# A change to a kernel

A Trainium2 kernel in raw Bass. Each change is traced through the code before it is run; then its result is given, and at the end why.

## The inputs

From the reference program:

~~~python
kernel_name = 'mk_adaln_d1_jaxref_r4_9c84b6'
~~~

The reference program's inputs, by name, type and shape:

~~~text
L0_attn_X: float32 [4, 512, 512]
L0_attn_W_in: float32 [1536, 512]
L0_attn_b_in: float32 [1536]
L0_attn_W_out: float32 [512, 512]
L0_attn_b_out: float32 [512]
L0_ffn_gate_w: float32 [64, 512]
L0_ffn_gu_w: float32 [64, 256, 512]
L0_ffn_dp_w: float32 [64, 512, 128]
L0_ffn_sh_gate_w: float32 [128, 512]
L0_ffn_sh_up_w: float32 [128, 512]
L0_ffn_sh_down_w: float32 [512, 128]
L0_ffn_sh_gate1_w: float32 [1, 512]
L0_c: float32 [4, 512]
L0_wmod: float32 [512, 3072]
~~~

## The kernel

This version passes the check below. Parts that the changes do not touch are left out, as marked.

~~~python
from contextlib import ExitStack
import numpy as np
import concourse.bass as bass
from concourse import mybir
ALU = mybir.AluOpType
ACT = mybir.ActivationFunctionType
F32 = mybir.dt.float32
BF16 = mybir.dt.bfloat16
I32 = mybir.dt.int32
U32 = mybir.dt.uint32
P = 128
BATCH = 4
SEQ = 512
D = 512
KC = D // P
TPB = SEQ // P
TOKENS = BATCH * SEQ
TILES = TOKENS // P
ROT = D // 2
HALF = ROT // 2
EXPERTS = 64
TOPK = 8
INNER = 128
EV = EXPERTS + 1
GU = 2 * INNER
WROW = KC * GU + D
WSLOTS = 4
SLOT_COLS = TOKENS // P
PAIRS = TOKENS * TOPK
XW = D + EXPERTS
EXPERT_TILES = TOKENS * TOPK // P + EXPERTS
PLAN = EXPERT_TILES + 8
ROUND = 8
AHEAD = 7
YBUFS = 4
# ... lines 36 to 47 stand in the diff
ROOT_GUESS = 1.8348545e-20
C_ID, C_TRI, C_TRI65, C_FLAT = 0, 128, 256, 256 + EV
CONSTS = C_FLAT + PLAN
# ... lines 51 to 56 stand in the diff
    def mark(self, ins):
        ins.then_inc(self.sem, 1)
        self.n += 1
        return self.start + self.n
def build(nc, x_in, w_in, b_col, b_row, w_out, b_out, gates, experts, c_t, w_mod, tables, rope_rows,
          rope_cols, out):
    slots = nc.dram_tensor("slot_table", [P * EXPERTS * SLOT_COLS, 1], I32)
    h2_rows = nc.dram_tensor("h2_rows", [TOKENS, XW], F32)
    y_rows = nc.dram_tensor("y_rows", [PAIRS, D], F32)
    h2t_kept = nc.dram_tensor("h2t_kept", [P, KC * SEQ], F32)
    mod_rows = nc.dram_tensor("mod_rows", [BATCH, NMOD * D], F32)
    ctx = ExitStack()
    with ctx:
        def sb(name, shape, dt=F32):
            return ctx.enter_context(nc.sbuf_tensor(name, shape, dt))
        def sem(name):
            return ctx.enter_context(nc.semaphore(name))
        x = sb("x", [P, TILES * D])
        front = sb("front", [P, KC * NMOD * D])
        region = [front[:, i * KC * D:(i + 1) * KC * D] for i in range(NMOD)]
# ... lines 77 to 87 left out
        wqkv = sb("wqkv", [P, KC * 3 * D])
        win = wqkv[:, :].rearrange("p (k e) -> p k e", k=KC)
# ... lines 90 to 105 left out
        ident = const[:, C_ID:C_ID + P]
# ... lines 107 to 111 left out
        pair = sb("pair", [P, TILES, TOPK], I32)
        first_row = sb("first_row", [P, EXPERTS], I32)
# ... lines 114 to 119 left out
        mean_var = sb("mean_var", [P, TILES, 2])
        rstd = sb("rstd", [P, TILES])
        shift = sb("shift", [P, TILES])
        std = sb("std", [P, TILES])
# ... lines 124 to 135 left out
        replaced = sb("replaced", [P, TPB, EXPERTS])
        mask = sb("mask", [P, TPB, EV], BF16)
        seen = sb("seen", [P, TPB + 1, EV], BF16)
        etop = sb("etop", [P, TPB, EXPERTS])
        wtok = sb("wtok", [P, TPB, EXPERTS])
# ... lines 141 to 144 left out
        gate_sh = sb("gate_sh", [P, TILES])
        rank_i = sb("rank_i", [P, TPB, EXPERTS], I32)
        rank_c = sb("rank_c", [P, TPB, EXPERTS], I32)
        key = sb("key", [P, TPB, EXPERTS])
        ktop = sb("ktop", [P, TILES, TOPK])
        spot = sb("spot", [P, TPB, TOPK], I32)
        spot_p = sb("spot_p", [P, TPB, TOPK], I32)
        spot_c = sb("spot_c", [P, TPB, TOPK], I32)
        place = [sb(f"place{i}", [P, TPB, TOPK], I32) for i in range(2)]
        arow = region[5][:, 0:D]
        count_f = sb("count_f", [EV, 1])
        count_i = sb("count_i", [EV, 1], I32)
        tiles_i = sb("tiles_i", [EV, 1], I32)
        tiles_f = sb("tiles_f", [EV, 1])
        col_step = sb("col_step", [EV, 1])
        cum = sb("cum", [EV, 1])
        past = sb("past", [EV, PLAN])
        plan_f = sb("plan_f", [1, 2, PLAN])
        plan = sb("plan", [1, 2, PLAN], I32)
        cum_i = sb("cum_i", [1, EV], I32)
        rounds_f = sb("rounds_f", [1, 1])
        rounds_i = sb("rounds_i", [1, 1], I32)
        xg = [front[:, i * XW:(i + 1) * XW] for i in range(ROUND)]
        gid = sb("gid", [P, ROUND], I32)
        sid = sb("sid", [P, ROUND], I32)
        wgt = sb("wgt", [P, ROUND])
# ... lines 171 to 181 stand in the diff
                 + [qcos[:, :], qsin[:, :], shared_act[:, :], shared_inter[:, :]]
                 + [shared_w[:, i * D:(i + 1) * D] for i in range(3)] + [region[5][:, i * D:(i + 1) * D] for i in (2, 3)])
        early = [early[k * TILES:(k + 1) * TILES] for k in range(EARLY)]
        assert all(len(e) == TILES for e in early)
        modr = [h2[0:BATCH, 0:3, :], h2T[0:BATCH, 0:3, :]]
        bout_r = h2[0:BATCH, 3, :]
# ... lines 188 to 194 stand in the diff
        s_cT = sem("s_cT")
        s_small = sem("s_small")
        s_wmod_part = [sem(f"s_wmod0_{k}") for k in range(KC)]
        s_wmod = [sem(f"s_wmod{i}") for i in range(NMOD)]
        s_x0 = sem("s_x0")
        s_x1 = sem("s_x1")
        s_xrest = sem("s_xrest")
        s_win = [sem("s_win_q"), sem("s_win_k"), sem("s_win_v")]
        s_att = sem("s_att")
        s_late = sem("s_late")
        s_modw = sem("s_modw")
        s_rows_a = sem("s_rows_a")
        s_rows_b = sem("s_rows_b")
        s_rows_g = sem("s_rows_g")
        s_prefill = sem("s_prefill")
        s_h2w = sem("s_h2w")
        s_kept = sem("s_kept")
        s_again = sem("s_again")
        s_scat = [sem("s_scat0"), sem("s_scat1")]
# ... lines 214 to 277 left out
        s_place = sem("s_place")
        s_cnt = sem("s_cnt")
        s_ntile = sem("s_ntile")
        s_cum = sem("s_cum")
        s_past = sem("s_past")
        s_flat = sem("s_flat")
        s_plan = sem("s_plan")
        s_w = sem("s_w")
        s_xg = [sem(f"s_xg{i}") for i in range(ROUND)]
        s_gid = sem("s_gid")
        s_sid = sem("s_sid")
        s_wgt = sem("s_wgt")
        s_T = sem("s_T")
        s_xT = sem("s_xT")
        s_G = sem("s_G")
        s_sl = sem("s_sl")
        s_in = sem("s_in")
        s_I = sem("s_I")
        s_iT = sem("s_iT")
# ... lines 297 to 305 stand in the diff
        s_pre = sem("s_pre")
        s_pool_sum = sem("s_pool_sum")
        s_row3 = sem("s_row3")
        s_out = sem("s_out")
        x_view = x_in.rearrange("(b i p) d -> b p i d", i=TPB, p=P)
        out_view = out.rearrange("(g p) d -> p g d", p=P)
        x_tiles = x[:, :].rearrange("p (g d) -> p g d", g=TILES)
        h2_view = h2_rows[:, 0:D].rearrange("(b i p) d -> b p i d", i=TPB, p=P)
        w_view = h2_rows[:, D:XW].rearrange("(b i p) e -> b p i e", i=TPB, p=P)
        y_view = y_rows[:, :].rearrange("(g p k) d -> g p k d", p=P, k=TOPK)
        def x_at(g):
            return x[:, bass.ds(g * D, D)]
        def mod_row(m, b):
            return mod_rows[b, m * D:(m + 1) * D].unsqueeze(0).to_broadcast([P, D])
        def apart(eng):
            eng.nop(nofuse=True)
        FIRST_TURN = (3, 5, 6, 7)
        LAST = BATCH - 1
        KEPT, HELD = 1, 2
# ... lines 325 to 329 left out
        HT = TPB // 2
        def finish_h2(eng, b, tiles=range(TPB)):
            eng.wait_ge(s_rows_b, 32 * (b + 1))
            eng.wait_ge(s_tpC, KC * (b + 1))
            for i in tiles:
                eng.tensor_tensor(h2[:, i, :], h2[:, i, :], rows_b[:, 0, :], ALU.mult).then_inc(s_h2m, 1)
                eng.wait_ge(s_h2m, TPB * b + i + 1)
                eng.tensor_tensor(h2[:, i, :], h2[:, i, :], rows_b[:, 1, :], ALU.add).then_inc(s_h2, 1)
        def rounds_used(eng):
            return eng.value_load(rounds_i[0:1, 0:1], min_val=0, max_val=ROUNDS - 1) + 1
        block = ctx.enter_context(nc.Block())
        @block.sync
        def _(sp):
# ... lines 343 to 345 left out
            sp.dma_start(x_tiles[:, 0:TPB, :], x_view[0]).then_inc(s_x0, 16)
# ... lines 347 to 369 left out
            def store_rows(half):
                sp.wait_ge(s_modr, half + 1)
                sp.dma_start(mod_rows[:, :].rearrange("b (m d) -> b m d", m=NMOD)[:, 3 * half:3 * half + 3, :],
                             modr[half]).then_inc(s_modw, 16)
                sp.wait_ge(s_modw, 16 * (half + 1))
            store_rows(0)
            load_rows_a(0)
            sp.dma_start(x_tiles[:, TPB:2 * TPB, :], x_view[1]).then_inc(s_x1, 16)
            for m in range(3, NMOD):
                load_wmod(m)
            for b in range(2, BATCH):
                sp.dma_start(x_tiles[:, b * TPB:(b + 1) * TPB, :], x_view[b]).then_inc(s_xrest, 16)
# ... lines 382 to 387 left out
            sp.dma_start(slots[:, :].rearrange("(p c) w -> p (c w)", p=P), tbl[:, 0:EXPERTS * SLOT_COLS]).then_inc(s_prefill, 16)
# ... lines 389 to 409 left out
            def load_w(e):
                slot = (e & (WSLOTS - 1)) * WROW
                sp.dma_start(wqkv[:, bass.ds(slot, WROW)], experts[bass.ds(e, 1)].rearrange("o p w -> (o p) w")).then_inc(s_w, 16)
# ... lines 413 to 431 left out
            picks_in(2)
            load_table(2)
            picks_in(3)
            for i in range(3, len(PARTS)):
                load_table(i)
            sp.wait_ge(s_plan, 2)
            def next_w(e):
                done = sp.value_load(cum_i[0:1, bass.ds(e - WSLOTS, 1)], min_val=1, max_val=EXPERT_TILES)
                sp.wait_ge(s_d, done)
                apart(sp)
                sp.wait_ge(s_w, 16 * e - 16)
                apart(sp)
                load_w(e)
            def all_landed(e):
                tiles = sp.value_load(cum_i[0:1, e:e + 1], min_val=e, max_val=EXPERT_TILES)
                for j, landed in enumerate(s_sc):
                    sp.wait_ge(landed, ((tiles + (YBUFS - 1 - j)) >> (YBUFS.bit_length() - 1)) * 16)
                    apart(sp)
            def read_early(k, groups):
# ... lines 451 to 458 stand in the diff
                next_w(e)
# ... lines 460 to 495 stand in the diff
            pool.iota(tbl[:, :], pattern=[[0, DUMMY_COL + 1]], base=PAIRS, channel_multiplier=0).then_inc(s_fill, 1)
            pool.iota(pair[:, :, :], pattern=[[P * TOPK, TILES], [1, TOPK]], base=0, channel_multiplier=TOPK).then_inc(s_fill, 1)
            pool.iota(first_row[:, :], pattern=[[TOKENS, EXPERTS]], base=0, channel_multiplier=0).then_inc(s_fill, 1)
            def put_pair(b, i, k, done):
                pool.indirect_dma_start(
                    out=slots[:, :], out_offset=bass.IndirectOffsetOnAxis(ap=place[b % 2][:, i, k:k + 1], axis=0),
                    in_=pair[:, b * TPB + i, k:k + 1], in_offset=None).then_inc(done, 16)
            def scatter(b, first, last):
                pool.wait_ge(s_place, b + 1)
                for n in range(first, last):
                    put_pair(b, n // TOPK, n % TOPK, s_scat[b % 2])
            def scatter_picks(i, tiles):
                for k in PICKS[i]:
                    for n in tiles:
                        put_pair(LAST, n, k, s_scat_last[i])
            def landed(b, n):
                pool.wait_ge(s_scat[b % 2], 16 * (TOPK * TPB * (b // 2) + n))
            pool.wait_ge(s_rows_a, 48)
            for i in range(TPB):
# ... lines 515 to 518 left out
                pool.tensor_tensor(x_at(i), x_at(i), rows_a[:, 2, :], ALU.add).then_inc(s_first_res, 1)
                pool.wait_ge(s_first_res, 2 * i + 2)
                pool.tensor_tensor(x_at(i), x_at(i), res_t, ALU.add).then_inc(s_res, 1)
# ... lines 522 to 532 left out
            def gather(t, s):
                if not (isinstance(t, int) and t < ROUND):
                    pool.wait_ge(s_T, t - ROUND + 1)
                    pool.wait_ge(s_wgt, t - ROUND + 1)
                apart(pool)
                pool.indirect_dma_start(
                    out=xg[s], out_offset=None, in_=h2_rows[:, :],
                    in_offset=bass.IndirectOffsetOnAxis(ap=gid[:, s:s + 1], axis=0),
                    bounds_check=TOKENS - 1, oob_is_err=False).then_inc(s_xg[s], 16)
            def put_rows(t, s):
                pool.wait_ge(s_sid, t + 1)
                pool.wait_ge(s_y, t + 1)
                apart(pool)
# ... lines 546 to 558 left out
            first_gathers(range(0, 3))
            pool.wait_ge(s_scat_last[0], 16 * TPB * len(PICKS[0]))
            scatter_picks(2, range(TPB))
            first_gathers(range(3, 5))
            pool.wait_ge(s_scat_last[1], 16 * TPB * len(PICKS[1]))
            scatter_picks(3, range(TPB))
            first_gathers(range(5, AHEAD))
            def round_pool(r):
                for s in range(ROUND):
                    for n in ([AHEAD, AHEAD + 1] if s == 0 else [s + AHEAD + 1] if s + 1 < ROUND else []):
                        pool.wait_ge(s_gid, r * ROUND + n + 1)
                        gather(r * ROUND + n, n % ROUND)
                    put_rows(r * ROUND + s, s)
            round_pool(0)
            used = rounds_used(pool)
            with pool.Fori(1, ROUNDS) as r:
                with pool.If(r < used):
                    round_pool(r)
            for n in range(AHEAD):
# ... lines 578 to 584 stand in the diff
            sc.wait_ge(s_cT, 16)
            sc.activation(silu_c[:, :], cT[:, :], ACT.Silu).then_inc(s_silu, 1)
            def norm1(b):
                sc.wait_ge(s_mv, b + 1)
                if b:
                    sc.wait_ge(s_tpA, KC * b)
                    sc.wait_ge(s_res, TPB * b)
                for i in range(TPB):
                    sc.activation(xn[:, i, :], x_at(b * TPB + i), ACT.Identity, bias=shift[:, b * TPB + i:b * TPB + i + 1],
                                  scale=rstd[:, b * TPB + i:b * TPB + i + 1]).then_inc(s_xn, 1)
            def turned_h(b, part=range(KC)):
                sc.wait_ge(s_modv, 1)
                if b:
                    sc.wait_ge(s_q, KC * b)
                for c in part:
                    sc.wait_ge(s_tpA, KC * b + c + 1)
                    at = c * BATCH + b
                    sc.activation(hT[:, c, :], bank[c % 2 if b else FIRST_TURN[c]][:, :], ACT.Identity, bias=firstc[:, at:at + 1],
                                  scale=firstc[:, KC * BATCH + at:KC * BATCH + at + 1]).then_inc(s_hT, 1)
# ... lines 604 to 613 left out
            def take_q(b, part=range(KC)):
# ... lines 615 to 618 left out
                for c in part:
# ... lines 620 to 629 left out
            def turned_h2(b, part=range(KC)):
# ... lines 631 to 636 left out
                for c in part:
# ... lines 638 to 706 left out
            def take_x(t, s):
                sc.wait_ge(s_T, t + 1)
# ... lines 709 to 716 left out
            def own_pairs(t, r, s):
                col = sc.value_load(plan[0:1, 0, bass.ds(t, 1)], min_val=0, max_val=DUMMY_COL)
# ... lines 719 to 721 left out
                e = ((col >> (SLOT_COLS.bit_length() - 1)) + (EXPERTS - 1)) & (EXPERTS - 1)
                sc.activation(wgt[:, s:s + 1], xg[s][:, bass.ds(e + D, 1)], ACT.Copy).then_inc(s_wgt, 1)
                sc.activation(sid[:, s:s + 1], tbl[:, bass.ds(col, 1)], ACT.Copy).then_inc(s_sid, 1)
            def round_act(r):
                for s in range(ROUND):
                    take_x(r * ROUND + s + 2, s + 2)
                    if not isinstance(r, int):
                        pass
                    elif s + 1 < ROUND:
                        sc.wait_ge(s_tbl[PART_OF_TILE[s]], 16)
                    else:
                        for i in range(3, len(PARTS)):
                            sc.wait_ge(s_tbl[i], 16)
                    own_pairs(r * ROUND + s, r, s)
                    silu(r * ROUND + s, s)
            take_x(0, 0)
            take_x(1, 1)
            sc.wait_ge(s_plan, 2)
            round_act(0)
            used = rounds_used(sc)
# ... lines 742 to 747 stand in the diff
                ve.wait_ge(t.sem, t.mark(ins))
            t0 = Tally(s_v)
            ve.memset(ones_bf[:, :], 1.0).then_inc(s_cst, 1)
            ve.memset(ones1[:, :], 1.0).then_inc(s_cst, 1)
            step(t0, ve.memset(heads[:, :], 0.0))
            for i in range(TPB):
                ve.memset(heads[i * QUAD:i * QUAD + 1, :], 1.0).then_inc(s_cst, 1)
            ve.memset(mask[:, :, 0:1], 1.0).then_inc(s_cst, 1)
            ve.memset(seen[:, TPB, :], 0.0).then_inc(s_cst, 1)
            def one_over_root(t, n, to, last, cols=slice(0, TPB)):
                step(t, ve.tensor_scalar(to.bitcast(I32), var[:, n, cols].bitcast(I32), 1, 0x7fffffff,
                                         ALU.logical_shift_right, ALU.bitwise_xor))
                step(t, ve.tensor_scalar(to, to, ROOT_GUESS, None, ALU.mult))
                for i in range(3):
                    step(t, ve.scalar_tensor_tensor(out=corr[:, n, cols], in0=to, scalar=-0.5, in1=to, op0=ALU.mult, op1=ALU.mult))
                    step(t, ve.tensor_tensor(corr[:, n, cols], corr[:, n, cols], var[:, n, cols], ALU.mult))
                    done = ve.scalar_tensor_tensor(out=to, in0=corr[:, n, cols], scalar=1.5, in1=to, op0=ALU.add, op1=ALU.mult)
                    if last is None or i < 2:
                        step(t, done)
                    else:
                        done.then_inc(last, 1)
# ... lines 769 to 773 left out
            def stats1(b, t=None, tiles=range(TPB)):
# ... lines 775 to 778 left out
                for i in range(TPB):
                    ve.wait_ge(s_vl, a - TPB + 1 + i)
                    apart(ve)
                    c = t.mark(ve.bn_aggr(mean_var[:, b * TPB + i, :], stats[:, i, :]))
                ve.wait_ge(s_vl, c)
                step(t, ve.tensor_scalar(var[:, 0, :], mean_var[:, at, 1], LN_EPS, None, ALU.add))
# ... lines 785 to 788 left out
            def residual(b, tiles=range(TPB)):
                for i in tiles:
# ... lines 791 to 795 left out
                    ve.scalar_tensor_tensor(out=res_t, in0=rows_a[:, 1, :], scalar=std[:, g:g + 1], in1=xn[:, i, :],
                                            op0=ALU.add, op1=ALU.mult).then_inc(s_pres, 1)
                    ve.wait_ge(s_pres, g - TPB + 1)
                    ve.scalar_tensor_tensor(out=x_at(g), in0=res_t, scalar=mean_var[:, g, 0:1], in1=rows_a[:, 2, :],
                                            op0=ALU.add, op1=ALU.add).then_inc(s_res, 1)
# ... lines 801 to 805 left out
            t0.mark(ve.tensor_copy(first[0], mod_bank[0]))
            step(t0, ve.tensor_scalar(first[1], mod_bank[1], 1.0, None, ALU.add))
# ... lines 808 to 810 left out
            def away_from_zero(m, to):
# ... lines 812 to 819 left out
                step(t0, ve.tensor_scalar(mod_t[2], mod_t[0], -1.0, None, ALU.add))
# ... lines 821 to 823 left out
            step(t0, ve.tensor_tensor(mod_t[0], bout_r, first[0], ALU.add))
            t0.mark(ve.tensor_tensor(modr[0][:, 1, :], modr[0][:, 0, :], first[1], ALU.mult))
# ... lines 826 to 829 left out
            def keys_values(b, tiles=range(TPB), between=None):
                for i in tiles:
# ... lines 832 to 836 left out
                    t.mark(ve.tensor_tensor(kb, bank[2][:, :], bias_kv[:, 0, :], ALU.add))
# ... lines 838 to 843 left out
                    step(t, ve.tensor_tensor(kb[:, 0:ROT], kb[:, 0:ROT], rope_t[:, 0:ROT], ALU.add))
# ... lines 845 to 848 left out
                    step(t, ve.tensor_tensor(vb, bank[3][:, :], bias_kv[:, 1, :], ALU.add))
# ... lines 850 to 853 left out
            def key_roots(b):
# ... lines 855 to 861 left out
                assert t.n == VA - 6 * TPB, t.n
            def rope_queries(b):
# ... lines 864 to 874 left out
                ve.tensor_tensor(qT[:, 1, :], qT[:, 1, :], rope_q[1], ALU.add).then_inc(s_qro, 1)
                assert t.n == VQ - 1, t.n
# ... lines 877 to 894 left out
            def spots(b, at, t):
                step(t, ve.tensor_scalar(spot[:, at, :], ktop[:, b * TPB:(b + 1) * TPB, :][:, at, :], -1.0, None, ALU.add))
# ... lines 897 to 899 left out
            def places(b):
# ... lines 901 to 906 left out
                step(t, ve.tensor_tensor(rank_c[:, :, :], rank_i[:, :, :],
                                         first_row[:, :].unsqueeze(1).to_broadcast([P, TPB, EXPERTS]), ALU.bitwise_or))
                ve.scalar_tensor_tensor(out=key[:, :, :], in0=rank_c[:, :, :], scalar=1.0, in1=mask[:, :, 1:EV],
                                        op0=ALU.add, op1=ALU.mult).then_inc(s_key, 1)
# ... lines 911 to 917 left out
                assert t.n == VD, t.n
            def weights(b):
# ... lines 920 to 926 left out
                step(t, ve.tensor_scalar(sh1[:, :], esh[:, :], 1.0, None, ALU.add))
                ve.reciprocal(gate_sh[:, b * TPB:(b + 1) * TPB], sh1[:, :]).then_inc(s_gate, 1)
                step(t, ve.reciprocal(rsum[:, :], esum[:, :]))
                ve.tensor_tensor(wtok[:, :, :], wtok[:, :, :], rsum[:, :].unsqueeze(2).to_broadcast([P, TPB, EXPERTS]),
                                 ALU.mult).then_inc(s_wt, 1)
            VB = 3 * TPB + 12
            def add_x(b, i, t=None):
# ... lines 934 to 940 left out
                step(t, ve.tensor_tensor(g, bank[4 + i % 2][:, :], g, ALU.add))
                ve.nop().then_inc(s_or, 1)
                step(t, ve.bn_stats(stats2[:, i, :], g))
                apart(ve)
                step(t, ve.bn_aggr(mean_var2[:, i, :], stats2[:, i, :]))
            def roots2(b):
                t = Tally(s_vb, VB * b + 3 * TPB)
                step(t, ve.tensor_scalar(var[:, 1, :], mean_var2[:, :, 1], LN_EPS, None, ALU.add))
# ... lines 949 to 951 left out
                assert t.n == VB - 3 * TPB
            def roots2_half(b, j, t):
                at = slice(HT * j, HT * j + HT)
                step(t, ve.tensor_scalar(var[:, 1, at], mean_var2[:, at, 1], LN_EPS, None, ALU.add))
# ... lines 956 to 958 left out
            def choose_half(b, j, t):
# ... lines 960 to 975 left out
                for i in range(TPB)[at]:
                    step(t, ve.tensor_tensor(seen[:, i + 1, :], seen[:, i, :], mask[:, i, :], ALU.add))
# ... lines 978 to 980 left out
            def places_half(b, j, t):
# ... lines 982 to 989 left out
                step(t, ve.tensor_tensor(rank_c[:, at, :], rank_i[:, at, :],
                                         first_row[:, :].unsqueeze(1).to_broadcast([P, HT, EXPERTS]), ALU.bitwise_or))
                ve.scalar_tensor_tensor(out=key[:, at, :], in0=rank_c[:, at, :], scalar=1.0, in1=mask[:, at, 1:EV],
                                        op0=ALU.add, op1=ALU.mult).then_inc(s_key, 1)
# ... lines 994 to 999 left out
            def choose(b):
# ... lines 1001 to 1008 left out
                apart(ve)
# ... lines 1010 to 1017 left out
                for i in range(TPB):
                    step(t, ve.tensor_tensor(seen[:, i + 1, :], seen[:, i, :], mask[:, i, :], ALU.add))
                    ve.nop().then_inc(s_mask, 1)
                assert t.n == VC, t.n
# ... lines 1022 to 1030 left out
            def shared_sum(b, tiles=range(TPB)):
                for i in tiles:
                    g = b * TPB + i
                    ve.wait_ge(s_shd, g + 1)
                    ve.scalar_tensor_tensor(out=x_at(g), in0=bank[down_banks[b][i]][:, :], scalar=gate_sh[:, g:g + 1],
                                            in1=x_at(g), op0=ALU.mult, op1=ALU.add).then_inc(s_sht, 1)
            def tokens(t, n):
                col = ve.value_load(plan[0:1, 0, bass.ds(t, 1)], min_val=0, max_val=DUMMY_COL)
                if not (isinstance(t, int) and t < ROUND):
                    ve.wait_ge(s_T, t - ROUND + 1)
# ... lines 1041 to 1056 left out
            t0.mark(ve.tensor_scalar(modr[1][:, 0, :], mod_bank[4], 1.0, None, ALU.add))
# ... lines 1058 to 1067 left out
            for b in range(BATCH):
# ... lines 1069 to 1094 left out
                else:
# ... lines 1096 to 1112 left out
                    step(t0, ve.tensor_scalar(count_f[:, :], count_i[:, :], float(P - 1), None, ALU.add))
# ... lines 1114 to 1118 left out
                    step(t0, ve.tensor_scalar(col_step[:, :], tiles_f[:, :], -1.0, float(SLOT_COLS), ALU.mult, ALU.add))
# ... lines 1120 to 1122 left out
                    t0.mark(ve.tensor_copy(cum_i[:, :], bank[6][0:1, 8:8 + EV]))
                    step(t0, ve.tensor_scalar(rounds_f[:, :], bank[6][0:1, 8 + EV - 1:8 + EV], -1.0, None, ALU.add))
# ... lines 1125 to 1129 left out
                    t0.mark(ve.tensor_tensor(plan_f[:, 0, :], bank[7][0:1, 0:PLAN], const[0:1, C_FLAT:C_FLAT + PLAN], ALU.add))
# ... lines 1131 to 1142 left out
                    ve.wait_ge(s_sht, TILES)
            def gated(t, s):
                ve.wait_ge(s_wgt, t + 1)
# ... lines 1146 to 1151 left out
            def take_y(t, r, s):
                ve.wait_ge(s_d, t + 1)
                if not (isinstance(t, int) and t < YBUFS):
                    ve.wait_ge(s_sc[s % YBUFS], 16 * (ROUND // YBUFS) * r + 16 * (s // YBUFS))
                ve.tensor_copy(yb[s % YBUFS], bank[4 + s % 2][:, :]).then_inc(s_y, 1)
            def take_inter(t, s):
                ve.wait_ge(s_I, t + 1)
                if not (isinstance(t, int) and t < 2):
                    ve.wait_ge(s_d, t - 1)
                ve.tensor_copy(iT[s % 2], bank[6 + s % 2][:, 0:P]).then_inc(s_iT, 1)
            LISTS = [(), (5,), (6,), (7, 8), (9, 10), (11, 12), (13,), (14,)]
            def first_lists(s):
                for n in LISTS[s]:
                    if n < AHEAD:
                        first_tokens([n])
                    else:
                        if n == AHEAD:
                            for i in range(3, len(PARTS)):
                                ve.wait_ge(s_tbl[i], 16)
                        tokens(n, n % ROUND)
            def round_ve(r):
                for s in range(ROUND):
                    t = r * ROUND + s
                    if isinstance(r, int):
                        first_lists(s)
                    else:
                        tokens(t + AHEAD, (s + AHEAD) % ROUND)
                    if not (isinstance(t, int) and t < 1):
                        take_inter(t - 1, (s - 1) % 2)
                    gated(t, s)
                    if not (isinstance(t, int) and t < 2):
                        take_y(t - 2, r if s >= 2 else r - 1, (s - 2) % ROUND)
            round_ve(0)
            used = rounds_used(ve)
            with ve.Fori(1, ROUNDS) as r:
                with ve.If(r < used):
                    round_ve(r)
            take_inter(used * ROUND - 1, ROUND - 1)
# ... lines 1190 to 1221 stand in the diff
            def modulate(m, chunks=range(KC)):
                for k in chunks:
                    if m == 0:
                        pe.wait_ge(s_wmod_part[k], 16)
                    elif k == 0:
                        pe.wait_ge(s_wmod[m], 16)
                    mm = pe.matmul(mod_bank[m], silu_c[:, k * BATCH:(k + 1) * BATCH], wmod[m][:, k, :],
                                   start=(k == 0), stop=(k == KC - 1), tile_position=(0, QUAD if m == 1 else 0))
                if k == KC - 1:
                    mm.then_inc(s_mod, 1)
            def modulate_side_by_side(ms):
                for m in ms:
                    pe.wait_ge(s_wmod[m], 16)
                for k in range(KC):
                    for m in ms:
                        q = (NMOD - 1 - m) * QUAD
                        mm = pe.matmul(mod_bank[m], silu_c[:, k * BATCH:(k + 1) * BATCH], wmod[m][:, k, :],
                                       start=(k == 0), stop=(k == KC - 1), tile_position=(0, q))
                        if k == KC - 1:
                            mm.then_inc(s_mod_late, 1)
# ... lines 1242 to 1247 left out
            for c in range(KC):
                for i in range(TPB):
                    if c == 0:
                        pe.wait_ge(s_xn, i + 1)
                    mm = pe.transpose(bank[FIRST_TURN[c]][:, i * P:(i + 1) * P], xn[:, i, c * P:(c + 1) * P], ident)
                mm.then_inc(s_tpA, 1)
            pe.wait_ge(s_first, 1)
            for m in range(2):
                for c in range(KC):
                    at = (m * KC + c) * BATCH
                    mm = pe.transpose(bank[2][:, at:at + BATCH], first[m][:, c * P:(c + 1) * P], ident[0:BATCH, 0:BATCH])
            mm.then_inc(s_modT, 1)
            modulate(2, range(2, KC))
            def turn_h(b, part=range(KC)):
                for c in part:
# ... lines 1263 to 1268 left out
                    for i in range(TPB):
                        if c == 0:
                            pe.wait_ge(s_xn, TPB * b + i + 1)
                        mm = pe.transpose(bank[c % 2][:, i * P:(i + 1) * P], xn[:, i, c * P:(c + 1) * P], ident)
                    mm.then_inc(s_tpA, 1)
            def keys_values(b, *groups):
# ... lines 1275 to 1278 left out
                for i, j in groups or [(i, j) for i in range(TPB) for j in range(2)]:
                    if i or b:
                        pe.wait_ge(s_kvr, 2 * TPB * b + 2 * (i - 1) + j + 1)
                    for k in range(KC):
                        if b == 0 and i == 0:
                            pe.wait_ge(s_hT, k + 1)
                        mm = pe.matmul(bank[2 + j][:, :], hT[:, k, i * P:(i + 1) * P],
                                       win[:, k, (j + 1) * D:(j + 2) * D], start=(k == 0), stop=(k == KC - 1))
                    mm.then_inc(s_kv, 1)
            def queries(b, part=range(KC)):
                for c in part:
# ... lines 1290 to 1293 left out
                    for k in range(KC):
                        mm = pe.matmul(bank[4 + c % 2][:, :], win[:, k, c * P:(c + 1) * P], hT[:, k, :],
                                       start=(k == 0), stop=(k == KC - 1))
                    mm.then_inc(s_q, 1)
            def sum_keys(b):
# ... lines 1299 to 1302 left out
                for i in range(TPB):
                    at = slice(i * QUAD, (i + 1) * QUAD)
                    mm = pe.matmul(bank[7][at, :], krn[:, i:i + 1].to_broadcast([P, QUAD]), kv[:, i, :], start=True, stop=True,
                                   tile_position=(0, i * QUAD))
                    mm.then_inc(s_ar, 1)
            def turn_sums(b):
# ... lines 1309 to 1314 left out
                for c in range(KC):
                    mm = pe.matmul(bank[6][:, c:c + 1], arow[:, c * P:(c + 1) * P], heads[:, :], start=True, stop=True)
                mm.then_inc(s_as, 1)
            def project(b, i):
# ... lines 1319 to 1324 left out
                for k in range(KC):
                    mm = pe.matmul(bank[4 + i % 2][:, :], qT[:, k, i * P:(i + 1) * P], woa[:, k, :],
                                   start=(k == 0), stop=(k == KC - 1))
                mm.then_inc(s_o, 1)
            def turn_h2(b, part=range(KC)):
# ... lines 1330 to 1333 left out
                for c in part:
                    if c >= 2:
                        pe.wait_ge(s_h2T, KC * b + c - 1)
                    for i in range(TPB):
                        mm = pe.transpose(bank[c % 2][:, i * P:(i + 1) * P], h2[:, i, c * P:(c + 1) * P], ident)
                    mm.then_inc(s_tpC, 1)
            def score(b):
# ... lines 1341 to 1344 left out
                for i in range(TPB):
                    for k in range(KC):
                        mm = pe.matmul(bank[7][:, i * EV:(i + 1) * EV], h2T[:, k, i * P:(i + 1) * P], gate_w[:, k, :],
                                       start=(k == 0), stop=(k == KC - 1))
                    mm.then_inc(s_g, 1)
            def turn_h2_half(b, j):
# ... lines 1351 to 1353 left out
                for c in range(KC):
                    for i in range(HT):
                        o = HT * P * (c % 2) + i * P
                        mm = pe.transpose(bank[c // 2][:, o:o + P], h2[:, HT * j + i, c * P:(c + 1) * P], ident)
                    if c % 2:
                        mm.then_inc(s_tpC, 1)
            def score_half(b, j):
# ... lines 1361 to 1363 left out
                for i in range(HT * j, HT * j + HT):
                    for k in range(KC):
                        mm = pe.matmul(bank[7][:, i * EV:(i + 1) * EV], xn[:, k, i * P:(i + 1) * P], gate_w[:, k, :],
                                       start=(k == 0), stop=(k == KC - 1))
                    mm.then_inc(s_g, 1)
            def shared_gate_up(b, halves=range(2)):
# ... lines 1370 to 1379 left out
                for j in halves:
                    for k in range(KC):
                        at = k * GU + j * INNER
                        mm = pe.matmul(bank[gate_banks[b] + j][:, :], shared_w[:, at:at + INNER], h2T_of[b][:, k, :],
                                       start=(k == 0), stop=(k == KC - 1))
                if j == 1:
                    mm.then_inc(s_shg, 1)
# ... lines 1387 to 1424 left out
            for m in range(2):
                for c in range(KC):
                    at = (m * KC + c) * BATCH
                    mm = pe.transpose(bank[0][:, at:at + BATCH], modr[1][:, m, c * P:(c + 1) * P], ident[0:BATCH, 0:BATCH])
            mm.then_inc(s_modT, 1)
# ... lines 1430 to 1482 left out
            def turn(t, r, s):
                pe.wait_ge(s_xg[s], 16 * (r + 1))
                if not (isinstance(t, int) and t < 2):
                    pe.wait_ge(s_xT, t - 1)
                for k in range(KC):
                    mm = pe.transpose(bank[s % 2][:, k * P:(k + 1) * P], xg[s][:, k * P:(k + 1) * P], ident)
                mm.then_inc(s_T, 1)
            def gate_up(t, s, w):
                for k in range(KC):
                    mm = pe.matmul(bank[2 + s % 2][:, 0:GU], xT[s % 4][:, k, :], wqkv[:, bass.ds(w + k * GU, GU)],
                                   start=(k == 0), stop=(k == KC - 1))
                mm.then_inc(s_G, 1)
            def down(t, s, w):
                pe.wait_ge(s_iT, t + 1)
                if not (isinstance(t, int) and t < 2):
                    pe.wait_ge(s_y, t - 1)
                pe.matmul(bank[4 + s % 2][:, :], iT[s % 2], wqkv[:, bass.ds(w + KC * GU, D)],
                          start=True, stop=True).then_inc(s_d, 1)
            def turn_inter(t, s):
# ... lines 1502 to 1504 left out
                pe.transpose(bank[6 + s % 2][:, 0:P], inter[s % 2], ident).then_inc(s_I, 1)
            kept = [pe.alloc_register(n) for n in ("pe_last_but_one_at", "pe_last_at", "pe_next_at", "pe_next_loads")]
            def expert_of(t):
                e = pe.value_load(plan[0:1, 1, bass.ds(t, 1)], min_val=1, max_val=EXPERTS)
                return (e & (WSLOTS - 1)) * WROW, e * 16
            def round_pe(r):
                again = not isinstance(r, int)
                w, loaded = {}, {}
                if again:
                    for i in range(3):
                        w[i - 2] = pe.snap(kept[i], min_val=0, max_val=(WSLOTS - 1) * WROW)
                    loaded[0] = pe.snap(kept[3], min_val=16, max_val=16 * EXPERTS)
                else:
                    w[0], loaded[0] = expert_of(r * ROUND)
                for s in range(ROUND):
# ... lines 1520 to 1526 left out
                    w[s + 1], loaded[s + 1] = expert_of(t + 1)
                    if not again and s == 1:
                        pe.wait_ge(s_sht, TILES)
                    if again or t >= 1:
                        turn_inter(t - 1, (s - 1) % 2)
                    if again or t >= 2:
                        down(t - 2, (s - 2) % 2, w[s - 2])
                for i in range(3):
                    pe.reg_mov(kept[i], w[ROUND - 2 + i])
                pe.reg_mov(kept[3], loaded[ROUND])
            pe.wait_ge(s_plan, 2)
            pe.wait_ge(s_shi, BATCH)
            turn(0, 0, 0)
            turn(1, 0, 1)
            round_pe(0)
            used = rounds_used(pe)
            with pe.Fori(1, ROUNDS) as r:
                with pe.If(r < used):
                    round_pe(r)
            end = used * ROUND
# ... lines 1547 to 1566 stand in the diff
    c[:, C_TRI:C_TRI + P] = np.triu(np.ones((P, P)), 1)
    c[:EV, C_TRI65:C_TRI65 + EV] = np.triu(np.ones((EV, EV)))
    c[:, C_FLAT:C_FLAT + PLAN] = np.arange(PLAN)
    inv = (1.0 / np.float32(10000.0) ** (np.arange(0, ROT, 2, dtype=np.float32) / np.float32(ROT))).astype(np.float32)
    freqs = np.arange(SEQ, dtype=np.float32)[:, None] * inv[None, :]
    cos = np.cos(freqs.astype(np.float64)).astype(np.float32)
    sin = np.sin(freqs.astype(np.float64)).astype(np.float32)
    by_row = lambda a: np.ascontiguousarray(a.reshape(TPB, P, ROT).transpose(1, 0, 2))
    rows = np.stack([by_row(np.concatenate([cos, cos], 1)), by_row(np.concatenate([-sin, sin], 1))])
    cols = np.ascontiguousarray(np.stack([cos.T, sin.T]))
    return c, rows, cols
def _layout(i):
    g = {n: np.asarray(a) for n, a in i.items()}
    order = np.concatenate([np.arange(0, ROT, 2), np.arange(1, ROT, 2), np.arange(ROT, D)])
    qkv = np.concatenate([order, D + order, 2 * D + order])
    chunks = lambda a: np.ascontiguousarray(a.reshape(KC, P, -1).transpose(1, 0, 2))
    w_in = chunks(g["L0_attn_W_in"][qkv].T)
    b_in = g["L0_attn_b_in"][qkv]
    w_out = chunks(g["L0_attn_W_out"].T[order])
    gates = chunks(np.concatenate([g["L0_ffn_sh_gate1_w"], g["L0_ffn_gate_w"]]).T)
# ... lines 1587 to 1599 left out
def kernel(**inputs):
# ... lines 1601 to 1604 left out
    for name, a in _layout(inputs).items():
        arrays[f"in_{name}"] = a
        args.append(nc.dram_tensor(f"in_{name}", a.shape, mybir.dt.from_np(a.dtype), kind="ExternalInput").ap())
# ... lines 1608 to 1611 left out
~~~

## The check

Each version is built for the chip and then run in the instruction-level simulator with its race detector on. The run must end, and the outputs must be finite and agree with the reference within bounds. A version can fail by a data race, a semaphore race, a deadlock, NaN or inf, wrong values, a read of memory that it has not written, or a refusal by the build. The simulator fills memory that was never written with NaN and refuses most reads of bytes that still belong to an earlier tile. The race detector takes semaphore waits and drains, with what follows from them, as order. Queue order serves between TensorE's matmuls and transposes, except in the row-tile case below; on another engine it does not order a compute instruction's write after an earlier compute instruction's read, whatever the distance. It also counts as data races, when nothing orders them, two engines on one PSUM bank and 32-partition quadrant, reads included; two matmuls from different row tiles of one tiling mode into one bank and quadrant; and two Pool instructions in which different Q7 cores both read or both write the same 16 partitions, the cores being counted from each operand's start partition. A wait on an engine's compute instruction covers its earlier compute instructions. Most reads of SBUF or PSUM bytes last written under another tensor's name are refused, padding included.

## Change 1, to the kernel above

~~~diff
--- before.py
+++ after.py
@@ -36,12 +36,12 @@
 ROUNDS = EXPERT_TILES // ROUND
 assert AHEAD <= ROUND == PLAN - EXPERT_TILES
 DUMMY_COL = EV * SLOT_COLS
-BACK = 5
-SOON = 2
-FIRST_SUMS = 2 * BACK
+HALVES = 10
+AHEAD_HALVES = HALVES - 1
+FIRST_ROWS = 8
 EARLY = 2
 LATE = TOPK - EARLY
-BY_PE = 4
+HALF_ROWS = LATE // 2
 NMOD = 6
 LN_EPS = 1e-5
 NEG = -3.0e38
@@ -51,6 +51,14 @@
 PICKS = [(7, 6, 5), (4, 3), (2, 1), (0,)]
 PARTS = [(1, 4), (4, 6), (6, 8), (8, 27), (27, 46), (46, EXPERTS + 1)]
 PART_OF_TILE = [0, 0, 0, 1, 1, 2, 2, 5]
+LOWER, UPPER = 1, 0
+READS = [(LOWER, g) for g in range(AHEAD_HALVES)] + [(UPPER, 0)]
+for g in range(1, TILES):
+    READS.append((UPPER, g))
+    if AHEAD_HALVES + g - 1 < TILES:
+        READS.append((LOWER, AHEAD_HALVES + g - 1))
+READ_AT = {half: n for n, half in enumerate(READS)}
+assert len(READ_AT) == 2 * TILES
 class Tally:
     def __init__(self, sem, start=0):
         self.sem, self.start, self.n = sem, start, 0
@@ -171,11 +179,9 @@
         xT = [h2T[:, i, :].rearrange("p (k t) -> p k t", k=KC) for i in range(4)]
         act, inter, iT = ([region[5][:, (2 * j + i) * P:(2 * j + i + 1) * P] for i in range(2)] for j in range(3))
         yb = [region[4][:, i * D:(i + 1) * D] for i in range(YBUFS)]
-        back_at = [((0, 1, 2), (9, 10, 11)), ((3, 4, 5), (12, 13, 14)), ((6, 7, 8), (23, 24, 25)),
-                   ((16, 17, 18), (26, 27, 28)), ((20, 21, 22), (29, 30, 31))]
-        back_half = [[(wqkv if h[0] >= 20 else front)[:, (h[0] % 20) * D:(h[0] % 20 + LATE // 2) * D]
-                      .rearrange("p (k d) -> p k d", k=LATE // 2) for h in halves] for halves in back_at]
-        back = [[half[:, k, :] for half in halves for k in range(LATE // 2)] for halves in back_half]
+        half_at = [9, 12, 23, 0, 26, 29, 3, 6, 20, 16]
+        half_rows = [(wqkv if a >= 20 else front)[:, (a % 20) * D:(a % 20 + HALF_ROWS) * D].rearrange("p (k d) -> p k d", k=HALF_ROWS)
+                     for a in half_at]
         early = ([wo[:, i, :] for i in range(4)] + [xn[:, i, :] for i in range(4)] + [h2[:, i, :] for i in range(4)]
                  + [rows_a[:, i, :] for i in range(3)] + [rows_b[:, i, :] for i in range(2)] + [bias_kv[:, i, :] for i in range(2)]
                  + [r[:, 2 * i:2 * i + 2, :].rearrange("p a c -> p (a c)") for r in (kcos, ksin) for i in range(2)]
@@ -188,7 +194,7 @@
         first = [h2T[0:BATCH, 3, :], shared_inter[0:BATCH, :]]
         mod_t = [shared_w[0:BATCH, i * D:(i + 1) * D] for i in range(3)]
         bank = [ctx.enter_context(nc.psum_tensor(f"bank{i}", [P, 512], F32)) for i in range(8)]
-        sum_bank = [bank[i] for i in (0, 1, 2, 3, 6)]
+        sum_bank = [bank[i] for i in (0, 1, 2, 3, 6, 7, 4, 5)]
         QUAD = P // TPB
         mod_bank = [bank[0][0:BATCH, :], bank[1][QUAD:QUAD + BATCH, :], bank[4][0:BATCH, :]] + [bank[6][q * QUAD:q * QUAD + BATCH, :] for q in (2, 1, 0)]
         s_const = sem("s_const")
@@ -297,9 +303,9 @@
         s_d = sem("s_d")
         s_y = sem("s_y")
         s_sc = [sem(f"s_sc{i}") for i in range(YBUFS)]
-        s_fl = [[sem(f"s_fl{i}a"), sem(f"s_fl{i}b")] for i in range(BACK)]
+        s_half = [sem(f"s_half{i}") for i in range(HALVES)]
         s_early = [sem(f"s_early{k}") for k in range(EARLY)]
-        s_esum = sem("s_esum")
+        s_taken = sem("s_taken")
         s_ft = sem("s_ft")
         s_fm = sem("s_fm")
         s_fo = sem("s_fo")
@@ -451,8 +457,19 @@
                 all_landed(EXPERTS - (TOPK - 1 - k))
                 for g in groups:
                     sp.dma_start(early[k][g], y_view[g, :, TOPK - 1 - k, :]).then_inc(s_early[k], 16)
-            def read_back(g, h):
-                sp.dma_start(back_half[g % BACK][h], y_view[g, :, h * LATE // 2:(h + 1) * LATE // 2, :]).then_inc(s_fl[g % BACK][h], 16)
+            def read_half(n):
+                h, g = READS[n]
+                sp.dma_start(half_rows[n % HALVES], y_view[g, :, h * HALF_ROWS:(h + 1) * HALF_ROWS, :]).then_inc(s_half[n % HALVES], 16)
+            def through_down(e):
+                done = sp.value_load(cum_i[0:1, e:e + 1], min_val=1, max_val=EXPERT_TILES)
+                sp.wait_ge(s_d, done)
+                apart(sp)
+            def through_gathered(used, first, last):
+                sp.wait_ge(s_wgt, used * ROUND + last + 1 - ROUND)
+                apart(sp)
+                for s in range(first, min(last + 1, AHEAD)):
+                    sp.wait_ge(s_xg[s], used * 16 + 16)
+                    apart(sp)
             with sp.Fori(WSLOTS + 1, EXPERTS - 3) as e:
                 next_w(e)
             for e in range(EXPERTS - 3, EV):
@@ -460,36 +477,34 @@
                 n = e - (EXPERTS - 3)
                 read_early(n // 2, range(TILES // 2 * (n % 2), TILES // 2 * (n % 2 + 1)))
             all_landed(EXPERTS - LATE // 2)
-            for g in range(3):
-                read_back(g, 1)
-            for g in range(3, BACK):
-                done = sp.value_load(cum_i[0:1, EXPERTS - BACK + g:EXPERTS - BACK + g + 1], min_val=1, max_val=EXPERT_TILES)
-                sp.wait_ge(s_d, done)
-                apart(sp)
-                read_back(g, 1)
-            def refill_second(g):
-                sp.wait_ge(s_row3, g - BACK + 1)
-                sp.wait_ge(s_pre, g - BACK + 1)
-                read_back(g, 1)
+            for n in range(3):
+                read_half(n)
+            used = rounds_used(sp)
+            through_gathered(used, 0, 2)
+            read_half(3)
+            through_down(EXPERTS - 2)
+            read_half(4)
+            through_down(EXPERTS - 1)
+            read_half(5)
+            through_gathered(used, 2, 5)
+            read_half(6)
+            through_gathered(used, 5, 7)
+            read_half(7)
+            through_down(EXPERTS)
             sp.wait_ge(s_w, 16 * EXPERTS)
-            for g in range(BACK, BACK + SOON):
-                refill_second(g)
-            used = rounds_used(sp)
+            read_half(8)
             for landed in s_sc:
                 sp.wait_ge(landed, used * (16 * ROUND // YBUFS))
             apart(sp)
-            for g in range(BACK):
-                read_back(g, 0)
-                if 1 <= g <= BACK - SOON:
-                    refill_second(BACK + SOON + g - 1)
-            for g in range(TILES):
-                if g + BACK < TILES:
+            read_half(9)
+            for n in range(HALVES, len(READS)):
+                h, g = READS[n - HALVES]
+                if h == LOWER:
+                    sp.wait_ge(s_row3, g + 1)
+                    sp.wait_ge(s_pre, g + 1)
+                else:
                     sp.wait_ge(s_ft, g + 1)
-                    read_back(g + BACK, 0)
-                    if g >= BACK:
-                        refill_second(g + BACK)
-                sp.wait_ge(s_fo, g + 1)
-                sp.dma_start(out_view[:, g:g + 1, :], x_tiles[:, g:g + 1, :]).then_inc(s_out, 16)
+                read_half(n)
             sp.wait_ge(s_out, 16 * TILES)
         @block.gpsimd
         def _(pool):
@@ -578,7 +593,8 @@
                 pool.wait_ge(s_xg[n], used * 16 + 16)
             for k in range(EARLY):
                 pool.wait_ge(s_early[k], 16 * TILES)
-            for g in range(FIRST_SUMS, TILES):
+            for g in range(TILES):
+                pool.wait_ge(s_pre, g + 1)
                 pool.tensor_tensor(early[0][g], early[0][g], early[1][g], ALU.add).then_inc(s_pool_sum, 1)
         @block.scalar
         def _(sc):
@@ -742,6 +758,9 @@
             with sc.Fori(1, ROUNDS) as r:
                 with sc.If(r < used):
                     round_act(r)
+            for g in range(TILES):
+                sc.wait_ge(s_fo, g + 1)
+                sc.dma_start(out_view[:, g:g + 1, :], x_tiles[:, g:g + 1, :]).then_inc(s_out, 16)
         @block.vector
         def _(ve):
             def step(t, ins):
@@ -1190,32 +1209,25 @@
             take_y(used * ROUND - 2, used - 1, ROUND - 2)
             take_y(used * ROUND - 1, used - 1, ROUND - 1)
             tf = Tally(s_fm)
-            def late_pair(g, into):
-                part = back[g % BACK]
-                ve.wait_ge(s_fl[g % BACK][1], 16 * (g // BACK + 1))
-                step(tf, ve.tensor_tensor(part[4], part[4], part[5], ALU.add))
-                ve.tensor_tensor(into[g], into[g], part[4], ALU.add).then_inc(s_pre, 1)
-            def early_pair(g):
-                ve.tensor_tensor(early[0][g], early[0][g], early[1][g], ALU.add).then_inc(s_esum, 1)
+            def lower_pair(g):
+                n = READ_AT[LOWER, g]
+                part = half_rows[n % HALVES]
+                ve.wait_ge(s_half[n % HALVES], 16 * (n // HALVES + 1))
+                step(tf, ve.tensor_tensor(part[:, 1, :], part[:, 1, :], part[:, 2, :], ALU.add))
+                ve.tensor_tensor(early[1][g], early[1][g], part[:, 1, :], ALU.add).then_inc(s_pre, 1)
             for k in range(EARLY):
                 ve.wait_ge(s_early[k], 16 * TILES)
-            for g in range(BACK):
-                late_pair(g, early[1])
-            ve.wait_ge(s_pre, BACK)
-            for g in range(FIRST_SUMS):
-                early_pair(g)
+            for g in range(AHEAD_HALVES):
+                lower_pair(g)
             for g in range(TILES):
-                if g < FIRST_SUMS:
-                    ve.wait_ge(s_esum, g + 1)
-                else:
-                    ve.wait_ge(s_pool_sum, g - FIRST_SUMS + 1)
-                if g >= BACK:
-                    late_pair(g, early[0])
-                    ve.wait_ge(s_pre, g + 1)
+                ve.wait_ge(s_pool_sum, g + 1)
                 ve.wait_ge(s_ft, g + 1)
-                step(tf, ve.tensor_tensor(early[0][g], early[0][g], sum_bank[g % BACK][:, :], ALU.add))
+                ve.tensor_tensor(early[0][g], early[0][g], sum_bank[g % FIRST_ROWS][:, :], ALU.add).then_inc(s_taken, 1)
+                ve.wait_ge(s_taken, g + 1)
                 step(tf, ve.tensor_tensor(early[0][g], early[0][g], rows_g[:, g // TPB, :], ALU.mult))
                 ve.tensor_tensor(x_at(g), x_at(g), early[0][g], ALU.add).then_inc(s_fo, 1)
+                if AHEAD_HALVES + g < TILES:
+                    lower_pair(AHEAD_HALVES + g)
         @block.tensor
         def _(pe):
             pe.wait_ge(s_silu, 1)
@@ -1547,20 +1559,29 @@
             turn_inter(end - 1, 1)
             for n in range(2):
                 down(end - 2 + n, n, pe.snap(kept[n], min_val=0, max_val=(WSLOTS - 1) * WROW))
-            def late_row(g, k):
-                pe.wait_ge(s_fl[g % BACK][k // (LATE // 2)], 16 * (g // BACK + 1))
-                return pe.matmul(sum_bank[g % BACK][:, :], ident, back[g % BACK][k], start=(k == BY_PE - 1), stop=(k == BY_PE - 2))
+            def first_row(g):
+                n = READ_AT[LOWER, g]
+                if g >= FIRST_ROWS:
+                    pe.wait_ge(s_taken, g - FIRST_ROWS + 1)
+                pe.wait_ge(s_half[n % HALVES], 16 * (n // HALVES + 1))
+                pe.matmul(sum_bank[g % FIRST_ROWS][:, :], ident, half_rows[n % HALVES][:, 0, :], start=True, stop=False).then_inc(s_row3, 1)
+            def upper_rows(g):
+                n = READ_AT[UPPER, g]
+                pe.wait_ge(s_half[n % HALVES], 16 * (n // HALVES + 1))
+                for k in range(HALF_ROWS):
+                    mm = pe.matmul(sum_bank[g % FIRST_ROWS][:, :], ident, half_rows[n % HALVES][:, k, :], start=False, stop=(k == HALF_ROWS - 1))
+                mm.then_inc(s_ft, 1)
             pe.wait_ge(s_xT, end + 2)
             apart(pe)
-            for g in range(BACK):
-                late_row(g, BY_PE - 1).then_inc(s_row3, 1)
+            for g in range(FIRST_ROWS):
+                if g == FIRST_ROWS - 2:
+                    pe.wait_ge(s_y, end)
+                    apart(pe)
+                first_row(g)
             for g in range(TILES):
-                if g >= BACK:
-                    pe.wait_ge(s_fo, g - BACK + 1)
-                    late_row(g, BY_PE - 1).then_inc(s_row3, 1)
-                for k in range(BY_PE - 2):
-                    late_row(g, k)
-                late_row(g, BY_PE - 2).then_inc(s_ft, 1)
+                upper_rows(g)
+                if 1 <= g and g + FIRST_ROWS - 1 < TILES:
+                    first_row(g + FIRST_ROWS - 1)
 def _constants():
     c = np.zeros((P, CONSTS), np.float32)
     c[:, C_ID:C_ID + P] = np.eye(P)
~~~

### Trace

1. The diff, in order:
- Constants: BACK, SOON, FIRST_SUMS and BY_PE go. HALVES=10, AHEAD_HALVES=9, FIRST_ROWS=8 and HALF_ROWS=3 come in.
- READS and READ_AT: the order of 32 half reads.
- `half_at`/`half_rows`: ten buffers of three D-wide rows in `front` and `wqkv`.
- `sum_bank`: now eight banks, (0,1,2,3,6,7,4,5).
- Semaphores: `s_half[10]` and `s_taken` replace `s_fl` and `s_esum`.
- SP: `read_half`, `through_down`, `through_gathered`, and a new refill loop. The output stores leave SP.
- Pool: sums all 16 early pairs after `s_pre`.
- ACT: issues the output DMAs after `s_fo`.
- VE: `lower_pair`, then the final loop with `s_taken`.
- PE: `first_row` and `upper_rows`.

2. Buffer map. D=512. `front` has 24 D-rows and `wqkv` has 12. `xg[i]` is `front[:, i*576:(i+1)*576]`, so eight of them fill columns 0..4607, which is D-rows 0..8. `yb` is `region[4]`, rows 16..19. WROW = 4*256+512 = 1536 = 3 rows, so halves 20, 23, 26 and 29 are weight slots 0, 1, 2 and 3. Expert 61 sits in slot 1, 62 in slot 2, 63 in slot 3, 64 in slot 0. The ten halves (9,12,23,0,26,29,3,6,20,16) do not overlap and stay in bounds.

3. READS. n=0..8 is LOWER 0..8 and n=9 is UPPER 0. Then n=10 is UPPER 1, n=11 LOWER 9, and so on to n=22 UPPER 7, n=23 LOWER 15, then n=24..31 UPPER 8..15. That makes 32 entries, so the assert holds.

4. Does the refill loop hang? n=10 waits for READS[0], `s_row3`>=1 and `s_pre`>=1; both come from reads already issued. n=18 waits for LOWER 8, so `s_row3`>=9. `first_row(8)` follows `upper_rows(1)` and needs `s_taken`>=1 and n=8; VE gives `s_taken` 1 after `s_ft` 1 and `s_pool_sum` 1. n=19 waits for `s_ft`>=1. The last, n=31, needs READS[21]=LOWER 14, and `first_row(14)` needs `s_taken`>=7, which needs UPPER 6 at n=20. No cycle appears.

5. PSUM. `first_row` for g=6,7 uses banks 4 and 5 after `pe.wait_ge(s_y, end)`, so VE's copies in `take_y` are done. Bank 7 at g=5: VE's `take_inter(end-1)` read it, and `down(end-1)` had waited for `s_iT`>=end. Banks 0 and 1 are behind `s_xT`>=end+2. Reuse at g>=8 waits for `s_taken`. Each group starts with `start=True` in a bank of its own. These close.

6. Sums. Pool waits for `s_pre` g+1 before it reads `early[1][g]`. VE waits for `s_pool_sum` g+1 before it adds to `early[0][g]`. `lower_pair` touches rows 1 and 2 of a half while PE reads row 0, and refills wait for both. ACT stores after `s_fo`. These close.

7. First early reads. n=0,1 write rows 9..14 and n=2 writes slot 1, after `all_landed(61)`, which implies the down matmuls of expert 61 are done. Rows 9..14 are outside `xg` and `yb`.

8. `read_half(3)` writes `front` columns 0..1535: all of `xg[0]` and `xg[1]` and part of `xg[2]`. The guard is `through_gathered(used, 0, 2)`. With end = used*8 it waits for `s_wgt`>=end-5, then `s_xg[0..2]`>=used*16+16. The latter says that the look-ahead gathers of tiles end, end+1 and end+2 have landed. Does anything still read them? ACT's `round_act` calls `take_x(r*ROUND+s+2, s+2)`, and `take_x` waits for `s_T`>=t+1. In the last round, s=6 and s=7 therefore need turns of tiles end and end+1, and PE's `pe.wait_ge(s_xT, end + 2)` confirms them. `turn(end, ..., 0)` waits for `s_xg[0]`>=used*16+16 and transposes `xg[0]`; `turn(end+1)` does so with `xg[1]`. These reads come after exactly the landings that SP waits for.

9. Is SP ordered after those two turns by another way? `s_wgt`>=end-5 means `own_pairs(end-6)`, preceded on ACT by `take_x(end-4)`, which knows only `s_T`>=end-3. `gather(end+2)` on Pool waits for `s_T`>=end-5 and `s_wgt`>=end-5, and follows `put_rows(end-7)`, whose `s_y` implies `down(end-7)`, issued in PE's trip for tile end-5. `all_landed(61)` covers only tiles through cum[61]; experts 62 to 64 and padding follow. With 16384 pairs over 64 experts, about 256 each, those three usually hold two or three tiles each, so this wait stops well before the turn of tile end. Of the `s_wgt` values, only `s_wgt`>=end would imply `s_T`>=end+2 (ACT takes end+1 before `own_pairs(end-1)`), and that comes with `through_gathered(used, 5, 7)`, after `read_half(3)` is issued. The old code wrote these rows only after every `s_sc` count of the used rounds, which implied `down(end-1)` and all turns. The DMA write of half 3 and the PE transposes of `xg[0]`, `xg[1]` are unordered.

10. Halves 6 and 7 (columns 1536..4607) cover `xg[2]`..`xg[7]`. No look-ahead turn reads these slots, their own turns and weight copies are behind `s_wgt`, and `range(first, min(last + 1, AHEAD))` covers gathers in slots 2..6. Closed.

11. `read_half(8)` writes weight slot 0 after `through_down(EXPERTS)`, that is `s_d`>=cum[64]. When cum[64] is less than end, padding tiles run too, and `expert_of` is bounded by EXPERTS, so for tiles past all experts it presumably gives 64, again slot 0; the plan's computation is left out. Their down matmuls would still read slot 0, and `s_wgt`>=end does not cover them. This is a second likely race. `read_half(9)` over `yb` waits for all scatters and closes.

12. Weighing. No hang, build fault or shape fault shows. The overwritten look-ahead tiles are surplus, so values would probably survive, but the race detector counts the unordered DMA write and PE read. The forecast is a data race on `xg[0]`/`xg[1]` at `read_half(3)`, with slot 0 at `read_half(8)` behind it.

Verdict before the run: it fails with a data race (chance of passing: 6 in 100).

### Result

The version failed with a data race.

~~~text
RaceCondition: Single-core race (core 0)
WRITE(front) without proper synchronization with prior op READ(front) which is PE instruction #2191, but this WRITE is only synchronized with PE instructions through #2170. The current op is SDMA packets on HWDGE queue of SP (qSPDynamicHW) engines 0,1,2,3,4,5,6,7,8,9,10,11,12,13,14,15 (#170 on engine 0).
Prior Instruction I-6569 :  PE Matmult wait:S[s_xT]>=R[PE_tmp_6566] out=[dt.float32@bank0_set:[[512, 128], [1, 128]]] in=[dt.float32@const_set:[[521, 128], [1, 128]], dt.float32@front_set:[[12288, 128], [1, 128]]] start_tensor_calc=True stop_tensor_calc=True is_transpose=True tile_size=(128, 128) tile_position=(0, 0) 
Current Instruction I-515 :  SP DMACopy out=[dt.float32@front_set:[[12288, 128], [1, 1536]]] in=[dt.float32@y_rows_set+1574400:[[4096, 128], [1, 1536]]] queue=qSPDynamicHW mode=Copy oob_is_err=True cce_op=AluOpType.bypass single_packet=False ant_dge_precooked=True  update:S[s_half3]+=16
~~~

## Trying a fix

Steps 8 and 9 found it: SDMA write I-515 (1536 columns of `front`, `s_half3`) is `read_half(3)`; read I-6569, PE #2191, is a look-ahead transpose of `xg`, while `s_wgt` orders SP only through #2170. Issuing it after `through_gathered(used, 5, 7)` supplies the order. Step 11's likely slot 0 race is mended too.

~~~diff
--- before.py
+++ after.py
@@ -180,5 +180,5 @@
         act, inter, iT = ([region[5][:, (2 * j + i) * P:(2 * j + i + 1) * P] for i in range(2)] for j in range(3))
         yb = [region[4][:, i * D:(i + 1) * D] for i in range(YBUFS)]
-        half_at = [9, 12, 23, 0, 26, 29, 3, 6, 20, 16]
+        half_at = [9, 12, 23, 26, 29, 3, 6, 0, 20, 16]
         half_rows = [(wqkv if a >= 20 else front)[:, (a % 20) * D:(a % 20 + HALF_ROWS) * D].rearrange("p (k d) -> p k d", k=HALF_ROWS)
                      for a in half_at]
@@ -481,15 +481,16 @@
                 read_half(n)
             used = rounds_used(sp)
+            through_down(EXPERTS - 2)
+            read_half(3)
+            through_down(EXPERTS - 1)
+            read_half(4)
+            through_gathered(used, 2, 5)
+            read_half(5)
+            through_gathered(used, 5, 7)
+            read_half(6)
             through_gathered(used, 0, 2)
-            read_half(3)
-            through_down(EXPERTS - 2)
-            read_half(4)
-            through_down(EXPERTS - 1)
-            read_half(5)
-            through_gathered(used, 2, 5)
-            read_half(6)
-            through_gathered(used, 5, 7)
             read_half(7)
-            through_down(EXPERTS)
+            sp.wait_ge(s_d, used * ROUND)
+            apart(sp)
             sp.wait_ge(s_w, 16 * EXPERTS)
             read_half(8)
~~~

`s_wgt` at end follows `take_x(end + 1)`, hence `s_T` at end+2, so both look-ahead turns precede the write of rows 0 to 2. `s_d` at end covers padding tiles in slot 0. Each buffer keeps its own guard under the new numbering, and no MoE round waits for these reads, so no cycle arises. The remaining risk is a hidden race in the new PSUM or early-sum order, or in the left-out lines. Chance of passing: 82 in 100.

The patched version passed the check.

The pass confirms that the reorder cures the reported race: the rows of `xg[0]` and `xg[1]` are refilled only after `s_wgt` >= end. It gives up some of the early issue of the refill of rows 0 to 2. The try credits `s_wgt` with the order through #2170, but the message names no wait, and step 9 does not bear this out. There `s_wgt` >= end-5 brings the turns only through tile end-4, and the landing of `gather(end+2)`, which follows `put_rows(end-7)`, brings `down(end-7)`. That `down` is the later of the two if each trip of PE turns two tiles ahead, as the two turns before `round_pe(0)` suggest; the lines that would show it are left out. The `s_d` line, which delays slot 0 until the last `down`, was not tested alone, and its need rests on left-out plan lines, as the try's "likely" says. The patched version was not run on a chip.

## Why change 1 failed

The rule is the check's: a wait on an engine's compute instruction covers that instruction, the engine's earlier compute instructions, and what follows from them. A gather's landing is also what the look-ahead turn waits for, so it cannot order that turn's read before a refill. Before the change, the full `s_sc` counts stood ahead of every read-back into rows 0 to 2 of `front`.

On a chip the order is equally open, but in the printed code the racing turns are surplus: no printed tail line multiplies tile end or end+1, and banks 0 and 1 restart with `start=True`. The outputs should survive; not run.

The trace in hindsight. Steps 8 and 9 decided it, and the run bears them out.

Step 9's "two or three tiles each" for the last experts is an estimate, and step 11's "presumably gives 64" rests on left-out plan lines. The first result does not settle step 11's slot 0 doubt at `read_half(8)`: that run stopped earlier. The patched version does not have that gap, because `sp.wait_ge(s_d, used * ROUND)` replaces `through_down(EXPERTS)` and covers padding tiles too. Step 12's surviving values remain not run.

To carry over. When a refill into gather buffers is moved earlier in a pipeline with look-ahead, check that its waits cover the last reader of each slot, surplus look-ahead reads included, and not only the landing of the gathers.
